# A change to a kernel

A Trainium2 kernel in raw Bass. Each change is traced through the code before it is run; then its result is given, and at the end why.

## The inputs

From the reference program:

~~~python
kernel_name = 'mk_adj_preln_d4_adj_r2_82f669'
~~~

The reference program's inputs, by name, type and shape:

~~~text
x: float32 [8, 1024, 128]
adj: int32 [8, 1024, 1024]
L0_gnn_W: float32 [256, 128]
L0_gnn_b: float32 [128]
L1_gnn_W: float32 [128, 128]
L1_gnn_a: float32 [256, 1]
L2_gnn_W: float32 [128, 128]
L2_gnn_b: float32 [128]
L2_gnn_a: float32 [4, 64]
L3_gnn_W: float32 [128, 128]
L3_gnn_a: float32 [256, 1]
~~~

## The kernel

This version passes the check below. Parts that the changes do not touch are left out, as marked.

~~~python
from contextlib import ExitStack
import concourse.bass as bass
from concourse import mybir
P = 128
F32 = mybir.dt.float32
BF16 = mybir.dt.bfloat16
I32 = mybir.dt.int32
U32 = mybir.dt.uint32
ALU = mybir.AluOpType
ACT = mybir.ActivationFunctionType
AX = mybir.AxisListType
S = 25
EPS = 1e-5
SLOPE = 0.2
RSQRT_SEED = 0x5F3759DF
STEEP = 2.0 ** 100
class Chain:
    def __init__(self, eng, sem):
        self.eng, self.sem, self.n = eng, sem, 0
    def __call__(self, ins):
        self.n += 1
        return ins.then_inc(self.sem, 1)
    def settle(self, n=None):
        self.eng.wait_ge(self.sem, self.n if n is None else n)
    def restart(self):
        self.settle()
        self.eng.sem_clear(self.sem)
        self.n = 0
def graph_layers(nc, x, adj, w0, b0, w1, a1, w2, b2, a2, w3, a3, out):
    B, N, C = x.shape
    T = N // P
    HEADS = [0, 1, a2.shape[0], 1]
    HM = max(HEADS)
    G0 = [0, 0, 1, 1 + HM]
    NG = sum(HEADS)
    GROUPS = [0, 1, 2, 1]
    A0 = [0, 0, T, 3 * T]
    NA = 4 * T
    QUAD = 4
    Q = N // QUAD
    KV = 8 * ((S + 7) // 8)
    SLOTS = 3
    ROWS = N + 1
    CH = 2
    TC = T // CH
    assert C == P and N % P == 0 and T == 8 and HM == 4 and B % 2 == 0
    H0_TURNS = (3, 5)
    def width(layer):
        return C // HEADS[layer] + 1
    def second_group(layer, i):
        if layer != 2 or not -1 <= i < T - 1:
            return []
        return [(HM // 2 + q // T, q % T) for q in range(2 * i + 3 if i >= 0 else 0, min(2 * i + 5, 2 * T))]
    ALONE = T // 2
    def shared(k, t):
        return k != G0[2] or t < ALONE
    def rough_count(k, t):
        return k * T - (k > G0[2]) * (T - ALONE) + t + 1
    NR = rough_count(NG - 1, T - 1)
    LISTS = {
        (1, -1): (3, 2), (1, 0): (4, 3), (1, 3): (5, 4), (2, -1): (6, 5), (2, 8): (7, 6), (3, -1): (None, 7),
        (3, 2): (8, None), (3, 4): (9, 8), (3, 6): (10, 9),
    }
    MAXIMA = {(1, -1): 0, (1, 5): 1, (2, 0): 2, (2, 12): 3, (3, -1): 4, (3, 0): 5, (3, 3): 6, (3, 7): 7}
    TURNS = {(1, -1): 4, (1, 1): 5, (1, 5): 6, (1, 7): 7, (3, 1): 8, (3, 3): 9, (3, 5): 10, (3, 7): 11}
    CODES = {(1, -1): 3, (1, 0): 4, (1, 3): 5, (2, -1): 6, (2, 8): 7, (3, 2): 8, (3, 4): 9, (3, 6): 10}
    HALF_NORMS = ((1, 6), (2, 12))
    EARLY = 3
    def ahead(b, t, more2):
        return [(b + 1 + t // T, t % T)] if t < T or more2 else []
    table = nc.dram_tensor("h0_table", (B * ROWS, C), F32).ap()
    table_v = table.rearrange("(b r) c -> b r c", r=ROWS)
    x_v = x.rearrange("b (t p) c -> b p t c", p=P)
    out_v = out.rearrange("b (t p) c -> b p t c", p=P)
    adj_v = adj.rearrange("b (t p) n -> b t p n", p=P)
    with ExitStack() as ctx:
        def sb(name, shape, dt=F32):
            return ctx.enter_context(nc.sbuf_tensor(name, shape, dt))
        def ps(name, shape, dt=F32):
            return ctx.enter_context(nc.psum_tensor(name, shape, dt))
        def sem(name):
            return ctx.enter_context(nc.semaphore(name))
        ident = sb("ident", [P, P])
        ident_bf = sb("ident_bf", [P, P], BF16)
        ones = sb("ones", [P, P])
# ... lines 86 to 91 left out
        b0_row = sb("b0_row", [1, C])
        wr = [None] + [sb(f"wr{l}", [P, C + 3 * HEADS[l]]) for l in (1, 2, 3)]
        wa1 = [None] + [sb(f"wa1_{l}", [P, HEADS[l], P]) for l in (1, 2, 3)]
        b2_all = sb("b2_all", [P, C + 3 * HM])
        b2_col = sb("b2_col", [P, 1])
# ... lines 97 to 107 left out
        near = sb("near", [P, KV * QUAD])
        index = sb("index", [P, T, KV], U32)
        idle = sb("idle", [1, 2])
        gathered = sb("gathered", [P, SLOTS, S * C])
        agg = sb("agg", [P, T, C])
        x_next = sb("x_next", [P, T, C])
        xc = sb("xc", [P, T, C])
        h = sb("h", [P, T, C])
        hT = sb("hT", [P, N])
        stats = sb("stats", [P, T, 6])
        meanvar_one = sb("meanvar_one", [P, T, 2])
        meanvar = sb("meanvar", [P, B, T, 2])
        var = sb("var", [P, B, T])
        root = sb("root", [P, B, T])
# ... lines 122 to 147 left out
        room = edges[:, :, :, :].bitcast(F32).rearrange("p h t n -> p (h t n)")
        x_all = room[:, 0:B * T * C].rearrange("p (b t c) -> p b t c", b=B, t=T)
        h_all = room[:, B * T * C:2 * B * T * C].rearrange("p (b t c) -> p b t c", b=B, t=T)
        b2_row = aggT[0:1, 2 * P:2 * P + C + 3 * HM]
        w_turned = (hT[:, C:2 * C], hT[:, 2 * C:3 * C])
        ps_mask = ps("ps_mask", [P, T, P], BF16)
        ps_x = ps("ps_x", [P, 2, 512])
        ps_s = ps("ps_s", [P, 2, 512])
        ps_acc = ps("ps_acc", [P, 2, 512])
        ps_small = ps("ps_small", [P, 512])
        ps_code = ps_small[:, 512 - Q:512]
        ps_w = [ps_acc[:, 0, :], ps_acc[:, 1, :]]
        ps_wa = [ps_s[:, 0, :], ps_acc[:, 0, :], ps_acc[:, 1, :]]
        def s1_row(g):
            return (ps_s, ps_x)[g % 2][:, :, :]
        weights_in = sem("weights_in")
        consts_ready = sem("consts_ready")
        diag_ready = sem("diag_ready")
        wprep_ps = sem("wprep_ps")
        wprep_sb = sem("wprep_sb")
        weights_ready = sem("weights_ready")
        all_loaded = [sem("all_loaded0"), sem("all_loaded1")]
        x_loaded = sem("x_loaded")
        h0_loaded = sem("h0_loaded")
        table_stored = sem("table_stored")
        rows_stored = [sem("rows_stored0"), sem("rows_stored1")]
        adj_loaded = sem("adj_loaded")
        gather_done = [sem(f"gather_done{k}") for k in range(SLOTS)]
        chain_done = sem("chain_done")
        adj_cast = sem("adj_cast")
        mask_ps = sem("mask_ps")
        mask_next_ready = sem("mask_next_ready")
        mask_ready = sem("mask_ready")
        codes_ps = sem("codes_ps")
        codes_used = sem("codes_used")
        index_ready = sem("index_ready")
        idle_done = sem("idle_done")
        gather_free = sem("gather_free")
        norm_ready = sem("norm_ready")
        h_ready = sem("h_ready")
        turned_ps = sem("turned_ps")
        turned_sb = sem("turned_sb")
        sage_ps = sem("sage_ps")
        sage_used = sem("sage_used")
        wh_ps = sem("wh_ps")
        wh_sb = sem("wh_sb")
# ... lines 194 to 217 left out
        def _(sp):
            def load(dst, src):
                sp.dma_start(dst, src, allow_slow_non_contiguous=True).then_inc(weights_in, 16)
            def load_adj(b, t):
                if not (isinstance(b, int) and b * T + t == 0):
                    sp.wait_ge(adj_cast, b * T + t)
                sp.dma_start(adj_in[:, :], adj_v[b, t]).then_inc(adj_loaded, 16)
            def table_rows(b):
                return table_v[b, 0:N, :].rearrange("(t p) c -> p t c", p=P)
            def store_half(b, half):
                ts = slice(half * T // 2, (half + 1) * T // 2)
                sp.wait_ge(x_done, 2 * b + half + 1)
                sp.dma_start(out_v[b][:, ts, :], xc[:, ts, :]).then_inc(rows_stored[half], 16)
            def turn(b, more, more2):
                if more:
                    for t in range(EARLY + 3, T + EARLY + 3):
                        if t == T + EARLY - 1:
                            sp.wait_ge(turned_ps, 10 * (b + 1))
                            sp.dma_start(h[:, :, :], table_rows(b + 1)).then_inc(h0_loaded, 16)
                        for at in ahead(b, t, more2):
                            load_adj(*at)
                        if t == T + EARLY + 1:
                            store_half(b, 0)
                        if t == EARLY + 3:
                            sp.wait_ge(sage_used, 2 * b + 2)
                            sp.dma_start(x_next[:, :, :], x_v[b + 1]).then_inc(x_loaded, 16)
                else:
                    store_half(b, 0)
                store_half(b, 1)
            for g in range(2):
                for b in range(g * B // 2, (g + 1) * B // 2):
                    sp.dma_start(x_all[:, b], x_v[b]).then_inc(all_loaded[g], 16)
                if g == 0:
                    load_adj(0, 0)
            sp.wait_ge(consts_ready, 3)
            for half in range(2):
                bs = slice(half * B // 2, (half + 1) * B // 2)
                sp.dma_start(table_v[bs, N, :], aggT[bs, N - C:N]).then_inc(rows_stored[half], 16)
            for t in range(1, 4):
                load_adj(0, t)
            for b in range(B):
                sp.wait_ge(h_ready, T * (b + 1))
                sp.dma_start(table_rows(b), h_all[:, b]).then_inc(table_stored, 16)
            load(w0_sb[:, :, :], w0.rearrange("(s k) o -> k s o", k=P))
            load(b0_row[:, :], b0.rearrange("(a n) -> a n", a=1))
            load(b2_row[:, 0:C], b2.rearrange("(a n) -> a n", a=1))
            load(b2_col[:, :], b2.rearrange("(n a) -> n a", a=1))
            load(wr[1][:, 0:C], w1)
            load(wr[3][:, 0:C], w3)
            load(hT[:, 0:C], w2)
            for l, a in ((1, a1), (3, a3)):
                for s in range(2):
                    load(aggT[:, 2 * l + s:2 * l + s + 1], a[s * C:(s + 1) * C, :])
            D = C // HM
            for s in range(2):
                for g in range(HM):
                    load(aggT[g * D:(g + 1) * D, 16 + s * HM + g:17 + s * HM + g],
                         a2[g, s * D:(s + 1) * D].rearrange("(d a) -> d a", a=1))
            sp.dma_start(x_next[:, :, :], x_v[0]).then_inc(x_loaded, 16)
            sp.wait_ge(table_stored, 16 * B)
            sp.dma_start(h[:, :, :], table_rows(0)).then_inc(h0_loaded, 16)
            for t in range(4, T):
                load_adj(0, t)
            for t in range(EARLY + 3):
                load_adj(1, t)
            with sp.Fori(0, B - 2) as b:
                turn(b, True, True)
            turn(B - 2, True, False)
            turn(B - 1, False, False)
            for half in range(2):
                sp.wait_ge(rows_stored[half], 16 + 16 * B)
        @block.gpsimd
        def _(pool):
            nc.gpsimd.iota(code_base[:, :], pattern=[[-16, Q]], base=16 * Q, channel_multiplier=0,
                           allow_small_or_imprecise_dtypes=True).then_inc(diag_ready, 1)
            nc.gpsimd.memset(idle[:, :], 0.0).then_inc(diag_ready, 1)
            pool.wait_ge(diag_ready, 2)
            pool.wait_ge(consts_ready, 2)
            for m in (ident_bf, ident):
                nc.gpsimd.affine_select(out=m[:, :], in_=m[:, :], compare_op=ALU.not_equal, fill=1.0, base=0,
                                        pattern=[[-1, P]], channel_multiplier=1).then_inc(diag_ready, 1)
            nc.gpsimd.memset(quad_bits[:, :], 0.0).then_inc(diag_ready, 1)
            for k in range(QUAD):
                pool.wait_ge(diag_ready, 5 + k)
                nc.gpsimd.affine_select(out=quad_bits[:, :], in_=quad_bits[:, :], compare_op=ALU.not_equal,
                                        fill=float(8 >> k), base=-k, pattern=[[-QUAD, P // QUAD]],
                                        channel_multiplier=1).then_inc(diag_ready, 1)
            for half in range(2):
                pool.wait_ge(rows_stored[half], 16)
            pool.wait_ge(table_stored, 16 * B)
            with pool.Fori(0, B) as b:
                for t in range(T):
                    pool.wait_ge(index_ready, b * T + t + 1)
                    nc.gpsimd.tensor_tensor(idle[:, 1:2], idle[:, 0:1], idle[:, 0:1], ALU.add)\
                      .then_inc(idle_done, 1)
                    pool.wait_ge(gather_free, 1)
                    pool.wait_ge(gather_free, b * T + t + (t < 2))
                    pool.wait_ge(idle_done, b * T + t + 1)
                    for k in range(S):
                        nc.gpsimd.indirect_dma_start(
                            out=gathered[:, t % SLOTS, k * C:(k + 1) * C], out_offset=None, in_=table,
                            in_offset=bass.IndirectOffsetOnAxis(ap=index[:, t, k:k + 1], axis=0),
                        ).then_inc(gather_done[t % SLOTS], 16)
        @block.vector
        def _(dve):
            step = Chain(dve, chain_done)
            def row_stats(src, t):
                step(nc.vector.bn_stats(out=stats[:, t, :], in_=src[:, t, :]))
            def invert(bs, ts=slice(0, T)):
                v, r, q = var[:, bs, ts], rstd[:, bs, ts], root[:, bs, ts]
                step(nc.vector.tensor_scalar(v, meanvar[:, bs, ts, 1], EPS, None, ALU.add))
                step.settle()
                step(nc.vector.tensor_scalar(q.bitcast(I32), v.bitcast(I32), 1, None, ALU.logical_shift_right))
                step.settle()
                step(nc.vector.tensor_scalar(r.bitcast(I32), q.bitcast(I32), -1.0, float(RSQRT_SEED),
                                             ALU.mult, ALU.add))
                step.settle()
                for _ in range(3):
                    step(nc.vector.tensor_tensor(q, r, r, ALU.mult))
                    step.settle()
                    step(nc.vector.scalar_tensor_tensor(out=q, in0=q, scalar=-0.5, in1=v,
                                                        op0=ALU.mult, op1=ALU.mult))
                    step.settle()
                    step(nc.vector.scalar_tensor_tensor(out=r, in0=q, scalar=1.5, in1=r,
                                                        op0=ALU.add, op1=ALU.mult))
                    step.settle()
                nc.vector.scalar_tensor_tensor(out=shift[:, bs, ts], in0=meanvar[:, bs, ts, 0], scalar=-1.0, in1=r,
                                               op0=ALU.mult, op1=ALU.mult).then_inc(norm_ready, 1)
            def norm(tiles):
                step.settle()
                for t in tiles:
                    step(nc.vector.bn_aggr(out=meanvar[:, 0, t, :], in_=stats[:, t, :]))
                step.settle()
                invert(slice(0, 1), slice(tiles[0], tiles[-1] + 1))
            def largest(*pairs):
                done = [step.n for _ in pairs]
# ... lines 354 to 365 left out
            def list_parts(quads_of, neighbours_of):
                pairs = []
                step.settle()
                if neighbours_of:
                    b, t = neighbours_of
                    dve.wait_ge(codes_used, b * T + t + 1)
                    step(nc.vector.tensor_scalar(quad_up[:, :], top_int[:, :], 4, None, ALU.logical_shift_right))
                    up_done = step.n
                    step(nc.vector.tensor_tensor(
                        bits[:, :, :], top_int[:, :].unsqueeze(2).to_broadcast([P, KV, QUAD]),
                        bit_of[:, :].unsqueeze(1).to_broadcast([P, KV, QUAD]), ALU.bitwise_and))
                    near_v = near[:, :].rearrange("p (k q) -> p k q", q=QUAD)
                    step.settle(up_done)
                    step(nc.vector.scalar_tensor_tensor(
                        out=near_v, in0=quad_up[:, :].unsqueeze(2).to_broadcast([P, KV, QUAD]), scalar=float(QUAD),
                        in1=place[:, :].unsqueeze(1).to_broadcast([P, KV, QUAD]), op0=ALU.mult, op1=ALU.subtract))
                    near_done = step.n
                if quads_of:
                    b, t = quads_of
                    dve.wait_ge(codes_ps, b * T + t + 1)
                    step(nc.vector.scalar_tensor_tensor(out=codes[:, :], in0=ps_code, scalar=0.0,
                                                        in1=code_base[:, :], op0=ALU.is_gt, op1=ALU.mult))
                    pairs.append((codes, top))
                if neighbours_of:
                    step.settle(near_done)
                    step(nc.vector.scalar_tensor_tensor(out=near_v, in0=bits[:, :, :], scalar=0.0, in1=near_v,
                                                        op0=ALU.is_gt, op1=ALU.mult))
                    pairs.append((near, top_near))
                if quads_of:
                    step.settle(step.n - (1 if neighbours_of else 0))
                    step(nc.vector.tensor_tensor(codes[:, :], codes[:, :], ps_code, ALU.add))
                largest(*pairs)
                if quads_of:
                    nc.vector.tensor_copy(top_int[:, :], top[:, :]).then_inc(codes_used, 1)
                if neighbours_of:
                    t = neighbours_of[1]
                    nc.vector.tensor_scalar(index[:, t, :], top_near[:, :], -1.0, first_row[:, 0:1],
                                            ALU.mult, ALU.add).then_inc(index_ready, 1)
            def next_rows():
                step.settle()
                step(nc.vector.tensor_scalar(first_row[:, :], first_row[:, :], float(ROWS), None, ALU.add))
                step.settle()
            def take_maximum(b, t):
                of_slot = len(range(t % SLOTS, T, SLOTS))
                dve.wait_ge(gather_done[t % SLOTS], b * (16 * S * of_slot) + 16 * S * (t // SLOTS + 1))
                nc.vector.tensor_reduce(agg[:, t, :], gathered[:, t % SLOTS, :].rearrange("p (k c) -> p c k", k=S),
                                        AX.X, ALU.max).then_inc(gather_free, 1)
            def beside(b, layer, i, more2):
                if (layer, i) in MAXIMA:
                    take_maximum(b + 1, MAXIMA[layer, i])
                if (layer, i) in LISTS:
                    quads_of, neighbours_of = ([] if t is None else ahead(b, t, more2) for t in LISTS[layer, i])
                    if LISTS[layer, i][1] == T and neighbours_of:
                        next_rows()
                    if quads_of or neighbours_of:
                        list_parts(*(at[0] if at else None for at in (quads_of, neighbours_of)))
            def attention(b, layer, more, more2):
                H, D1 = HEADS[layer], width(layer)
                D = D1 - 1
                HT = T * H
# ... lines 426 to 429 left out
                def small(tile):
                    return tile[:, 0:HT].rearrange("p (t h) -> p t h", h=H)
                def mark_edges(g, tiles):
                    k = G0[layer] + g
                    for t in tiles:
                        dve.wait_ge(rough_ready, b * NR + rough_count(k, t if shared(k, t) else ALONE - 1))
                        if shared(k, t):
                            ins = nc.vector.tensor_tensor(edges[:, g, t, :], edges[:, g, t, :], mask[:, t, :], ALU.min)
                        else:
                            ins = nc.vector.scalar_tensor_tensor(
                                out=edges[:, g, t, :], in0=s1_row(k).rearrange("p a n -> p (a n)"),
                                scalar=minus_s2[:, t, g:g + 1], in1=mask[:, t, :],
                                op0=ALU.is_gt, op1=ALU.mult)
                        ins.then_inc(edges_ready, 1)
                dve.wait_ge(wh_sb, b * 24 + 8 * layer)
                if layer == 2:
                    step(nc.vector.tensor_tensor(wh[:, :, :], wh[:, :, :],
                                                 b2_all[:, :].unsqueeze(1).to_broadcast([P, T, C + 3 * H]), ALU.add))
                    step.settle()
                nc.vector.tensor_reduce(top_s2[:, 0:H], s2.rearrange("p t h -> p h t"), AX.X, ALU.max)\
                  .then_inc(top_ready, 1)
                nc.vector.tensor_scalar(small(s2_steep), minus_s2, -STEEP, None, ALU.mult).then_inc(steep_ready, 1)
                dve.wait_ge(top_turned, m + 1)
                step(nc.vector.tensor_reduce(top_row[0:H, :], ps_small[0:H, 0:P], AX.X, ALU.max))
                step.settle()
                nc.vector.tensor_scalar(top_diag[0:H, 0:H], ident[0:H, 0:H], top_row[0:H, 0:1], None, ALU.mult)\
                  .then_inc(top_diag_ready, 1)
                dve.wait_ge(top_spread, m + 1)
                step(nc.vector.tensor_copy(top_all[:, 0:H], ps_small[:, 0:H]))
                step.settle()
# ... lines 460 to 462 left out
                step.settle()
                nc.vector.tensor_scalar(t_neg[:, 0:HT], t_all[:, 0:HT], 0.0, None, ALU.min).then_inc(exp_in_ready, 1)
                nc.vector.tensor_scalar(t_pos[:, 0:HT], t_all[:, 0:HT], 0.0, None, ALU.max).then_inc(exp_in_ready, 1)
                dve.wait_ge(exp_ready, 2 * m + 1)
                step(nc.vector.tensor_scalar(f2n[:, 0:HT], f2[:, 0:HT], -1.0, None, ALU.mult))
                step.settle()
                cv = cols[:, 0:HT * 2 * D1].rearrange("p (t h s d) -> p t h s d", h=H, s=2, d=D1)
                whv = wh[:, :, 0:C].rearrange("p t (h d) -> p t h d", d=D)
                W = TC * H * 2 * D1
# ... lines 472 to 485 left out
                for c in range(CH):
                    dve.wait_ge(hi_ready, b * (3 * CH) + CH * (layer - 1) + c + 1)
                    nc.vector.tensor_tensor(cols[:, c * W:(c + 1) * W], cols[:, c * W:(c + 1) * W],
                                            part[:, 0, c * W:(c + 1) * W], ALU.subtract).then_inc(rest_ready, 1)
                if layer == 2:
                    mark_edges(0, range(0, 1))
                for c in range(CH):
                    dve.wait_ge(mid_ready, b * (3 * CH) + CH * (layer - 1) + c + 1)
                    dve.wait_ge(rest_ready, b * (3 * CH) + CH * (layer - 1) + c + 1)
                    step(nc.vector.tensor_tensor(part[:, 2, c * W:(c + 1) * W], cols[:, c * W:(c + 1) * W],
                                                 part[:, 1, c * W:(c + 1) * W], ALU.subtract))
                    step.settle()
                    nc.vector.tensor_scalar(
                        npart[:, :, c * W // 2:(c + 1) * W // 2].rearrange("p k (q d) -> p k q d", d=D1),
                        part[:, :, c * W:(c + 1) * W].rearrange("p k (q s d) -> p k q s d", s=2, d=D1)[:, :, :, 1, :],
                        -1.0, None, ALU.mult).then_inc(nparts_ready, 1)
                mark_edges(0, range(int(layer == 2), T))
                HG = H // GROUPS[layer]
                for g in range(1, HG):
                    mark_edges(g, range(T))
                for i in range(GROUPS[layer] * T):
# ... lines 507 to 515 left out
                    n = b * NA + A0[layer] + i
                    dve.wait_ge(acc_used, n + 1)
                    step.settle()
                    if layer == 3 and i == T // 2 + 1:
                        dve.wait_ge(x_done, 2 * b + 1)
                    pair = halves[:, i % 4 - 1:i % 4 + 1, :, 0:HG * D1]
                    nc.vector.tensor_tensor(numer[:, :, 0:HG * D1], pair[:, :, 0, :], pair[:, :, 1, :], ALU.add)\
                      .then_inc(pairs_used, 1)
                    dve.wait_ge(pairs_used, b * (NA // 2) + (A0[layer] + i + 1) // 2)
                    nv = numer[:, :, 0:HG * D1].rearrange("p k (h d) -> p k h d", d=D1)
                    step(nc.vector.reciprocal(rden[:, :, 0:HG], nv[:, :, :, D]))
# ... lines 527 to 538 left out
                    else:
                        for k in range(2):
                            for g in range(HG):
                                xs = xc[:, t - 1 + k, (g0 + g) * D:(g0 + g + 1) * D]
                                ins = nc.vector.scalar_tensor_tensor(
                                    out=xs, in0=numer[:, k, g * D1:g * D1 + D], scalar=rden[:, k, g:g + 1], in1=xs,
                                    op0=ALU.mult, op1=ALU.add)
                                if layer == 3 and k and i % (T // 2) == T // 2 - 1:
                                    ins.then_inc(x_done, 1)
# ... lines 548 to 555 left out
            def add_elu(b, pair):
                dve.wait_ge(elu_ready, b * (T // 2) + pair + 1)
                step.settle()
                xs = xc[:, 2 * pair:2 * pair + 2, :]
                step(nc.vector.scalar_tensor_tensor(out=xs, in0=y_neg[:, :, :], scalar=-1.0, in1=xs,
                                                    op0=ALU.add, op1=ALU.add))
                step.settle()
                for k in range(2):
                    row_stats(xc, 2 * pair + k)
            def turn(b, more, more2):
                dve.wait_ge(x_loaded, b * 16 + 16)
                for half in range(2):
                    tiles = range(half * 4, half * 4 + 4)
                    ts = slice(half * 4, half * 4 + 4)
                    dve.wait_ge(sage_ps, 2 * b + half + 1)
                    dve.wait_ge(rows_stored[half], b * 16 + 16)
                    nc.vector.scalar_tensor_tensor(
                        out=xc[:, ts, :], in0=ps_s[:, half, :].rearrange("p (t c) -> p t c", c=C), scalar=0.0,
                        in1=x_next[:, ts, :], op0=ALU.max, op1=ALU.add).then_inc(sage_used, 1)
                    dve.wait_ge(sage_used, 2 * b + half + 1)
                    for t in tiles:
                        row_stats(xc, t)
                    norm(tiles)
                for layer in (1, 2, 3):
                    if layer > 1:
                        norm(range(T // 2, T))
                    if more:
                        beside(b, layer, -1, more2)
                    attention(b, layer, more, more2)
            nc.vector.memset(ident[:, :], 0.0).then_inc(consts_ready, 1)
            nc.vector.memset(ident_bf[:, :], 0.0).then_inc(consts_ready, 1)
            nc.vector.memset(aggT[:, 16:N], 0.0).then_inc(consts_ready, 1)
            nc.vector.memset(first_row[:, :], float(N)).then_inc(gather_free, 2)
            step(nc.vector.memset(ones[:, :], 1.0))
            for k in range(QUAD):
                step(nc.vector.memset(bit_of[:, k:k + 1], 8 >> k))
                step(nc.vector.memset(place[:, k:k + 1], float(k)))
            step.restart()
            for g in range(2):
                dve.wait_ge(all_loaded[g], 16 * (B // 2))
                with dve.Fori(g * B // 2, (g + 1) * B // 2) as b:
                    for t in range(T):
                        step(nc.vector.bn_stats(out=stats[:, t, :], in_=x_all[:, b, t, :]))
                    step.settle()
                    for t in range(T):
                        step(nc.vector.bn_aggr(out=meanvar_one[:, t, :], in_=stats[:, t, :]))
                    step.settle()
                    step(nc.vector.tensor_copy(meanvar[:, b, :, :], meanvar_one[:, :, :]))
                    step.restart()
                invert(slice(g * B // 2, (g + 1) * B // 2))
                step.restart()
            dve.wait_ge(diag_ready, 1)
            dve.wait_ge(gather_free, 2)
            list_parts((0, 0), None)
            list_parts((0, 1), (0, 0))
            for n, l in enumerate((1, 3, 2)):
                H = HEADS[l]
                if l == 2:
                    dve.wait_ge(wprep_ps, 5)
                    step(nc.vector.tensor_copy(wr[2][:, 0:C], ps_x[:, 0, 0:C]))
                    step(nc.vector.tensor_copy(b2_row[:, C:C + 2 * H], ps_wa[2][0:1, 64:64 + 2 * H]))
                    step.settle()
                    nc.vector.scalar_tensor_tensor(
                        out=b2_row[:, C + 2 * H:C + 3 * H], in0=b2_row[:, C:C + H], scalar=-1.0,
                        in1=b2_row[:, C + H:C + 2 * H], op0=ALU.mult, op1=ALU.subtract).then_inc(wprep_sb, 1)
                    dve.wait_ge(wprep_ps, 6)
                    step(nc.vector.tensor_copy(b2_all[:, :], ps_x[:, 1, 0:C + 3 * H]))
                else:
                    dve.wait_ge(wprep_ps, 2 * n + 1)
                    nc.vector.tensor_copy(w_turned[n], ps_x[:, n, 0:C]).then_inc(wprep_sb, 1)
                    dve.wait_ge(wprep_ps, 2 * n + 2)
                step(nc.vector.tensor_copy(wr[l][:, C:C + 2 * H], ps_wa[n][:, 0:2 * H]))
                step(nc.vector.tensor_scalar(wr[l][:, C + 2 * H:C + 3 * H], ps_wa[n][:, H:2 * H],
                                             -1.0, None, ALU.mult))
                step.settle()
                for g in range(H):
                    nc.vector.tensor_scalar(wa1[l][:, g, :], ones[:, :], wr[l][:, C + g:C + g + 1], None,
                                            ALU.mult).then_inc(weights_ready, 1)
            for t in range(2, 4):
# ... lines 635 to 644 left out
            take_maximum(0, T - 1)
            step.restart()
            with dve.Fori(0, B - 2) as b:
                turn(b, True, True)
                step.restart()
            turn(B - 2, True, False)
            turn(B - 1, False, False)
        @block.scalar
        def _(act):
            def norm(src, dst, k, tiles):
                for t in tiles:
                    nc.scalar.activation(dst[:, t, :], src[:, t, :], ACT.Relu, bias=shift[:, k, t:t + 1],
                                         scale=rstd[:, k, t:t + 1]).then_inc(h_ready, 1)
            def cast_mask(b, t):
                n = b * T + t
                act.wait_ge(adj_loaded, b * (16 * T) + 16 * (t + 1))
                if not (isinstance(b, int) and n == 0):
                    act.wait_ge(mask_ps, n)
                nc.scalar.activation(adj_bf[:, :], adj_in[:, :], ACT.Copy).then_inc(adj_cast, 1)
            def keep_mask(b, t):
                act.wait_ge(mask_ps, b * T + t + 1)
                if not (isinstance(b, int) and b == 0):
                    act.wait_ge(mask_ready, (b - 1) * T + t + 1)
                nc.scalar.activation(mask_next[:, :, t * P:(t + 1) * P], ps_mask[:, :, :], ACT.Copy)\
                  .then_inc(mask_next_ready, 1)
            def keep_and_cast(b, t, more2):
                for at in ahead(b, t, more2):
                    keep_mask(*at)
                for at in ahead(b, t + 1, more2):
                    cast_mask(*at)
            def bring_forward(b, t):
                nc.scalar.activation(mask[:, :, t * P:(t + 1) * P], mask_next[:, :, t * P:(t + 1) * P], ACT.Copy)\
                  .then_inc(mask_ready, 1)
            def keep_turned(b, s, half, dst):
                act.wait_ge(turned_ps, b * 10 + 2 * s + half + 1)
                nc.scalar.activation(dst[:, half * 512:(half + 1) * 512], ps_x[:, half, :], ACT.Copy)\
                  .then_inc(turned_sb, 1)
            def rough_edges(b, k, tiles):
                layer = max(l for l in (1, 2, 3) if k >= G0[l])
                g = k - G0[layer]
                act.wait_ge(s1_ps, b * NG + k + 1)
                for t in tiles:
                    at = t * HEADS[layer] + g
                    nc.scalar.activation(edges[:, g, t, :], s1_row(k).rearrange("p a n -> p (a n)"), ACT.Relu,
                                         bias=s2_steep[:, at:at + 1], scale=STEEP).then_inc(rough_ready, 1)
            def attention(b, layer):
                H, D1 = HEADS[layer], width(layer)
                HT = T * H
                W = TC * H * 2 * D1
                if layer == 1:
                    act.wait_ge(norm_ready, b * 6 + 3)
                    norm(xc, h, 0, range(T // 2))
                keep_turned(b, layer + 1, 0, hT)
                act.wait_ge(norm_ready, b * 6 + 2 * layer + 2)
                norm(xc, h, 0, range(T // 2, T))
                keep_turned(b, layer + 1, 1, hT)
                for t in range(T):
                    act.wait_ge(wh_ps, b * 24 + 8 * (layer - 1) + t + 1)
                    nc.scalar.activation(wh[:, t, 0:C + 3 * H], ps_w[t % 2][:, 0:C + 3 * H], ACT.Copy)\
                      .then_inc(wh_sb, 1)
                act.wait_ge(steep_ready, b * 3 + layer)
                act.wait_ge(exp_in_ready, b * 6 + 2 * layer)
                nc.scalar.activation(f1[:, 0:HT], s2_rel[:, 0:HT], ACT.Exp)
                nc.scalar.activation(f2[:, 0:HT], s2_rel[:, 0:HT], ACT.Exp, scale=SLOPE)\
                  .then_inc(exp_ready, 1)
                for c in range(CH):
                    act.wait_ge(cols_ready, b * (3 * CH) + CH * (layer - 1) + c + 1)
                    nc.scalar.activation(part[:, 0, c * W:(c + 1) * W], cols[:, c * W:(c + 1) * W], ACT.Copy)\
                      .then_inc(hi_ready, 1)
# ... lines 714 to 716 left out
                for c in range(CH):
                    act.wait_ge(rest_ready, b * (3 * CH) + CH * (layer - 1) + c + 1)
                    nc.scalar.activation(part[:, 1, c * W:(c + 1) * W], cols[:, c * W:(c + 1) * W], ACT.Copy)\
                      .then_inc(mid_ready, 1)
# ... lines 721 to 725 left out
            def scale_halves(b, layer, i):
                H, D1 = HEADS[layer], width(layer)
                HG = H // GROUPS[layer]
                t, g0 = i % T, i // T * HG
                act.wait_ge(acc_ready, b * NA + A0[layer] + i + 1)
                if i >= 4 and i % 2 == 0:
                    act.wait_ge(pairs_used, b * (NA // 2) + (A0[layer] + i) // 2 - 1)
                acc = ps_acc[:, i % 2, 0:2 * HG * D1].rearrange("p (h s d) -> p h s d", h=HG, s=2)
                for g in range(HG):
# ... lines 735 to 739 left out
            def elu_exp(b, pair):
                act.wait_ge(y_neg_ready, b * (T // 2) + pair + 1)
                nc.scalar.activation(y_neg[:, :, :], y_neg[:, :, :], ACT.Exp).then_inc(elu_ready, 1)
            def turn(b, more, more2):
                keep_turned(b, 1, 1, aggT)
                for layer in (1, 2, 3):
                    for i in range(-1, GROUPS[layer] * T):
# ... lines 747 to 752 left out
                            rough_edges(b, G0[2] + g, [j])
                        scale_halves(b, layer, i)
                        if layer == 1 and i > 1 and i % 2:
                            elu_exp(b, i // 2 - 1)
                        if (layer, i - 1) in HALF_NORMS:
                            act.wait_ge(norm_ready, b * 6 + 2 * layer + 3)
                            norm(xc, h, 0, range(T // 2))
                        if more and layer == 3:
                            if i == 0:
                                act.wait_ge(mask_next_ready, b * T + 2 * T)
                            bring_forward(b + 1, i)
                            if i in H0_TURNS:
                                keep_turned(b + 1, 0, H0_TURNS.index(i), hT)
                    if layer == 1:
                        elu_exp(b, T // 2 - 1)
                if more:
                    keep_turned(b + 1, 1, 0, aggT)
            cast_mask(0, 0)
            for t in range(2):
                keep_mask(0, t)
                cast_mask(0, t + 1)
            for g in range(2):
                act.wait_ge(norm_ready, g + 1)
                with act.Fori(g * B // 2, (g + 1) * B // 2) as b:
                    norm(x_all[:, b], h_all[:, b], b, range(T))
            for t in range(2, T):
                keep_mask(0, t)
                cast_mask((t + 1) // T, (t + 1) % T)
            act.wait_ge(mask_next_ready, T)
            for t in range(T):
                bring_forward(0, t)
            for half in range(2):
                keep_turned(0, 0, half, hT)
            keep_mask(1, 0)
            cast_mask(1, 1)
            keep_turned(0, 1, 0, aggT)
            for t in range(1, EARLY + 1):
                keep_mask(1, t)
                cast_mask(1, t + 1)
            with act.Fori(0, B - 2) as b:
                turn(b, True, True)
            turn(B - 2, True, False)
            turn(B - 1, False, False)
        @block.tensor
        def _(pe):
            def turn_mask(b, t):
                n = b * T + t
                pe.wait_ge(adj_cast, n + 1)
                if not (isinstance(b, int) and n == 0):
                    pe.wait_ge(mask_next_ready, n)
                for j in range(T):
                    ins = nc.tensor.transpose(ps_mask[:, j, :], adj_bf[:, j * P:(j + 1) * P], ident_bf[:, :])
                ins.then_inc(mask_ps, 1)
            def make_codes(b, t):
                n = b * T + t
                pe.wait_ge(mask_next_ready, n + 1)
                if not (isinstance(b, int) and n == 0):
                    pe.wait_ge(codes_used, n)
                for j in range(T):
                    ins = nc.tensor.matmul(ps_code[:, j * (P // QUAD):(j + 1) * (P // QUAD)],
                                           mask_next[:, j, t * P:(t + 1) * P], quad_bits[:, :],
                                           start=True, stop=True)
                ins.then_inc(codes_ps, 1)
            def turn_features(b, s, half, src, norms=None):
                if s:
                    pe.wait_ge(turned_sb, b * 10 + 2 * s + half - 1)
                for t in range(4 * half, 4 * half + 4):
                    if norms is not None:
                        pe.wait_ge(h_ready, norms + t + 1)
                    ins = nc.tensor.transpose(ps_x[:, half, t % 4 * P:(t % 4 + 1) * P], src[:, t, :], ident[:, :])
                ins.then_inc(turned_ps, 1)
            def turn_early(b, k):
                if k == 0:
                    pe.wait_ge(h0_loaded, b * 16 + 16)
                if k == 2:
                    pe.wait_ge(gather_free, b * T + T // 2 + 2)
                turn_features(b, k // 2, k % 2, (h, h, agg)[k])
            def sage_part(s, t, src, stop):
                o = ps_s[:, t // 4, t % 4 * P:(t % 4 + 1) * P]
                return nc.tensor.matmul(o, src[:, t * P:(t + 1) * P], w0_sb[:, s, :], start=False, stop=stop,
                                        skip_group_check=True)
            def sage_bias():
                for t in range(T):
                    nc.tensor.matmul(ps_s[:, t // 4, t % 4 * P:(t % 4 + 1) * P], ones[0:1, :], b0_row[:, :],
                                     start=(t % 4 == 0), stop=False, skip_group_check=True)
            def sage_h(b):
                pe.wait_ge(turned_sb, b * 10 + 2)
                for t in range(T):
                    sage_part(0, t, hT, stop=False)
            def sage(b):
                pe.wait_ge(gather_free, b * T + T + 2)
                turn_features(b, 1, 1, agg)
                for half in range(2):
                    pe.wait_ge(turned_sb, b * 10 + 3 + half)
                    for t in range(4 * half, 4 * half + 4):
                        ins = sage_part(1, t, aggT, stop=(t % 4 == 3))
                    ins.then_inc(sage_ps, 1)
            def beside(b, layer, i, more2):
                if (layer, i) in CODES:
                    if i == 0:
                        pe.wait_ge(exp_in_ready, b * 6 + 2 * layer)
                    for at in ahead(b, CODES[layer, i], more2):
                        make_codes(*at)
                if (layer, i) in TURNS:
                    for at in ahead(b, TURNS[layer, i], more2):
                        turn_mask(*at)
            def attention(b, layer, more, more2):
                H, D1 = HEADS[layer], width(layer)
                m = b * 3 + (layer - 1)
                WW = C + 3 * H
                def spread_s1(g):
                    k = G0[layer] + g
                    for half in range(2):
                        ins = nc.tensor.matmul(s1_row(k)[:, half, :], wa1[layer][:, g, :],
                                               hT[:, half * 512:(half + 1) * 512], start=True, stop=True)
                    ins.then_inc(s1_ps, 1)
# ... lines 869 to 895 left out
                WJ = 2 * H * D1
                HG = H // GROUPS[layer]
# ... lines 898 to 925 left out
            def turn(b, more, more2):
                sage(b)
                for layer in (1, 2, 3):
                    if more:
                        beside(b, layer, -1, more2)
                    attention(b, layer, more, more2)
                if more:
                    turn_early(b + 1, 2)
                    sage_h(b + 1)
# ... lines 935 to 971 left out
_INS = ['x', 'adj', 'L0_gnn_W', 'L0_gnn_b', 'L1_gnn_W', 'L1_gnn_a', 'L2_gnn_W', 'L2_gnn_b', 'L2_gnn_a', 'L3_gnn_W',
        'L3_gnn_a']
_OUTS = [((8, 1024, 128), 'float32')]
def kernel(**inputs):
# ... lines 976 to 981 left out
    for name in _INS:
        a = _np.ascontiguousarray(inputs[name])
        arrays[f"in_{name}_dram"] = a
        args.append(nc.dram_tensor(f"in_{name}_dram", a.shape, _mybir.dt.from_np(a.dtype), kind="ExternalInput").ap())
    for i, (shape, dtype) in enumerate(_OUTS):
        dt = _mybir.dt.from_np(_np.dtype(dtype))
        args.append(nc.dram_tensor(f"out_{i}_dram", shape, dt, kind="ExternalOutput").ap())
# ... lines 989 to 993 left out
~~~

## The check

Each version is built for the chip and then run in the instruction-level simulator with its race detector on. The run must end, and the outputs must be finite and agree with the reference within bounds. A version can fail by a data race, a semaphore race, a deadlock, NaN or inf, wrong values, a read of memory that it has not written, or a refusal by the build. The simulator fills memory that was never written with NaN and refuses most reads of bytes that still belong to an earlier tile. The race detector takes semaphore waits and drains, with what follows from them, as order. Queue order serves between TensorE's matmuls and transposes, except in the row-tile case below; on another engine it does not order a compute instruction's write after an earlier compute instruction's read, whatever the distance. It also counts as data races, when nothing orders them, two engines on one PSUM bank and 32-partition quadrant, reads included; two matmuls from different row tiles of one tiling mode into one bank and quadrant; and two Pool instructions in which different Q7 cores both read or both write the same 16 partitions, the cores being counted from each operand's start partition. A wait on an engine's compute instruction covers its earlier compute instructions. Most reads of SBUF or PSUM bytes last written under another tensor's name are refused, padding included.

## Change 1, to the kernel above

~~~diff
--- before.py
+++ after.py
@@ -61,7 +61,7 @@
         (1, -1): (3, 2), (1, 0): (4, 3), (1, 3): (5, 4), (2, -1): (6, 5), (2, 8): (7, 6), (3, -1): (None, 7),
         (3, 2): (8, None), (3, 4): (9, 8), (3, 6): (10, 9),
     }
-    MAXIMA = {(1, -1): 0, (1, 5): 1, (2, 0): 2, (2, 12): 3, (3, -1): 4, (3, 0): 5, (3, 3): 6, (3, 7): 7}
+    MAXIMA = {(1, -1): 0, (1, 5): 1, (2, 0): 2, (2, 9): 3, (3, -1): 4, (3, 0): 5, (3, 3): 6, (3, 7): 7}
     TURNS = {(1, -1): 4, (1, 1): 5, (1, 5): 6, (1, 7): 7, (3, 1): 8, (3, 3): 9, (3, 5): 10, (3, 7): 11}
     CODES = {(1, -1): 3, (1, 0): 4, (1, 3): 5, (2, -1): 6, (2, 8): 7, (3, 2): 8, (3, 4): 9, (3, 6): 10}
     HALF_NORMS = ((1, 6), (2, 12))
@@ -166,10 +166,10 @@
         wprep_ps = sem("wprep_ps")
         wprep_sb = sem("wprep_sb")
         weights_ready = sem("weights_ready")
-        all_loaded = [sem("all_loaded0"), sem("all_loaded1")]
+        all_loaded = [sem("first_loaded"), sem("others_loaded")]
         x_loaded = sem("x_loaded")
         h0_loaded = sem("h0_loaded")
-        table_stored = sem("table_stored")
+        table_stored = [sem("first_stored"), sem("others_stored")]
         rows_stored = [sem("rows_stored0"), sem("rows_stored1")]
         adj_loaded = sem("adj_loaded")
         gather_done = [sem(f"gather_done{k}") for k in range(SLOTS)]
@@ -244,20 +244,23 @@
                 else:
                     store_half(b, 0)
                 store_half(b, 1)
-            for g in range(2):
-                for b in range(g * B // 2, (g + 1) * B // 2):
-                    sp.dma_start(x_all[:, b], x_v[b]).then_inc(all_loaded[g], 16)
-                if g == 0:
+            def store_table(b):
+                sp.wait_ge(h_ready, T * (b + 1))
+                sp.dma_start(table_rows(b), h_all[:, b]).then_inc(table_stored[min(b, 1)], 16)
+            for b in range(B):
+                sp.dma_start(x_all[:, b], x_v[b]).then_inc(all_loaded[min(b, 1)], 16)
+                if b == 0:
                     load_adj(0, 0)
             sp.wait_ge(consts_ready, 3)
             for half in range(2):
                 bs = slice(half * B // 2, (half + 1) * B // 2)
                 sp.dma_start(table_v[bs, N, :], aggT[bs, N - C:N]).then_inc(rows_stored[half], 16)
-            for t in range(1, 4):
-                load_adj(0, t)
-            for b in range(B):
-                sp.wait_ge(h_ready, T * (b + 1))
-                sp.dma_start(table_rows(b), h_all[:, b]).then_inc(table_stored, 16)
+            load_adj(0, 1)
+            load_adj(0, 2)
+            store_table(0)
+            load_adj(0, 3)
+            for b in range(1, B):
+                store_table(b)
             load(w0_sb[:, :, :], w0.rearrange("(s k) o -> k s o", k=P))
             load(b0_row[:, :], b0.rearrange("(a n) -> a n", a=1))
             load(b2_row[:, 0:C], b2.rearrange("(a n) -> a n", a=1))
@@ -274,7 +277,7 @@
                     load(aggT[g * D:(g + 1) * D, 16 + s * HM + g:17 + s * HM + g],
                          a2[g, s * D:(s + 1) * D].rearrange("(d a) -> d a", a=1))
             sp.dma_start(x_next[:, :, :], x_v[0]).then_inc(x_loaded, 16)
-            sp.wait_ge(table_stored, 16 * B)
+            sp.wait_ge(table_stored[0], 16)
             sp.dma_start(h[:, :, :], table_rows(0)).then_inc(h0_loaded, 16)
             for t in range(4, T):
                 load_adj(0, t)
@@ -302,22 +305,27 @@
                 nc.gpsimd.affine_select(out=quad_bits[:, :], in_=quad_bits[:, :], compare_op=ALU.not_equal,
                                         fill=float(8 >> k), base=-k, pattern=[[-QUAD, P // QUAD]],
                                         channel_multiplier=1).then_inc(diag_ready, 1)
+            def gather(b, t, rows):
+                pool.wait_ge(index_ready, b * T + t + 1)
+                nc.gpsimd.tensor_tensor(idle[:, 1:2], idle[:, 0:1], idle[:, 0:1], ALU.add)\
+                  .then_inc(idle_done, 1)
+                pool.wait_ge(gather_free, 1)
+                pool.wait_ge(gather_free, b * T + t + (t < 2))
+                pool.wait_ge(idle_done, b * T + t + 1)
+                for k in range(S):
+                    nc.gpsimd.indirect_dma_start(
+                        out=gathered[:, t % SLOTS, k * C:(k + 1) * C], out_offset=None, in_=rows,
+                        in_offset=bass.IndirectOffsetOnAxis(ap=index[:, t, k:k + 1], axis=0),
+                    ).then_inc(gather_done[t % SLOTS], 16)
             for half in range(2):
                 pool.wait_ge(rows_stored[half], 16)
-            pool.wait_ge(table_stored, 16 * B)
-            with pool.Fori(0, B) as b:
+            pool.wait_ge(table_stored[0], 16)
+            for t in range(T):
+                gather(0, t, table[0:ROWS, :])
+            pool.wait_ge(table_stored[1], 16 * (B - 1))
+            with pool.Fori(1, B) as b:
                 for t in range(T):
-                    pool.wait_ge(index_ready, b * T + t + 1)
-                    nc.gpsimd.tensor_tensor(idle[:, 1:2], idle[:, 0:1], idle[:, 0:1], ALU.add)\
-                      .then_inc(idle_done, 1)
-                    pool.wait_ge(gather_free, 1)
-                    pool.wait_ge(gather_free, b * T + t + (t < 2))
-                    pool.wait_ge(idle_done, b * T + t + 1)
-                    for k in range(S):
-                        nc.gpsimd.indirect_dma_start(
-                            out=gathered[:, t % SLOTS, k * C:(k + 1) * C], out_offset=None, in_=table,
-                            in_offset=bass.IndirectOffsetOnAxis(ap=index[:, t, k:k + 1], axis=0),
-                        ).then_inc(gather_done[t % SLOTS], 16)
+                    gather(b, t, table)
         @block.vector
         def _(dve):
             step = Chain(dve, chain_done)
@@ -590,24 +598,28 @@
             for k in range(QUAD):
                 step(nc.vector.memset(bit_of[:, k:k + 1], 8 >> k))
                 step(nc.vector.memset(place[:, k:k + 1], float(k)))
-            step.restart()
-            for g in range(2):
-                dve.wait_ge(all_loaded[g], 16 * (B // 2))
-                with dve.Fori(g * B // 2, (g + 1) * B // 2) as b:
-                    for t in range(T):
-                        step(nc.vector.bn_stats(out=stats[:, t, :], in_=x_all[:, b, t, :]))
-                    step.settle()
-                    for t in range(T):
-                        step(nc.vector.bn_aggr(out=meanvar_one[:, t, :], in_=stats[:, t, :]))
-                    step.settle()
-                    step(nc.vector.tensor_copy(meanvar[:, b, :, :], meanvar_one[:, :, :]))
-                    step.restart()
-                invert(slice(g * B // 2, (g + 1) * B // 2))
-                step.restart()
+            def table_stats(b):
+                for t in range(T):
+                    step(nc.vector.bn_stats(out=stats[:, t, :], in_=x_all[:, b, t, :]))
+                step.settle()
+                for t in range(T):
+                    step(nc.vector.bn_aggr(out=meanvar_one[:, t, :], in_=stats[:, t, :]))
+                step.settle()
+                step(nc.vector.tensor_copy(meanvar[:, b, :, :], meanvar_one[:, :, :]))
+                step.settle()
+            dve.wait_ge(all_loaded[0], 16)
+            table_stats(0)
+            invert(slice(0, 1))
             dve.wait_ge(diag_ready, 1)
             dve.wait_ge(gather_free, 2)
             list_parts((0, 0), None)
             list_parts((0, 1), (0, 0))
+            dve.wait_ge(all_loaded[1], 16 * (B - 1))
+            step.restart()
+            with dve.Fori(1, B) as b:
+                table_stats(b)
+                step.restart()
+            invert(slice(1, B))
             for n, l in enumerate((1, 3, 2)):
                 H = HEADS[l]
                 if l == 2:
@@ -771,10 +783,11 @@
             for t in range(2):
                 keep_mask(0, t)
                 cast_mask(0, t + 1)
-            for g in range(2):
-                act.wait_ge(norm_ready, g + 1)
-                with act.Fori(g * B // 2, (g + 1) * B // 2) as b:
-                    norm(x_all[:, b], h_all[:, b], b, range(T))
+            act.wait_ge(norm_ready, 1)
+            norm(x_all[:, 0], h_all[:, 0], 0, range(T))
+            act.wait_ge(norm_ready, 2)
+            with act.Fori(1, B) as b:
+                norm(x_all[:, b], h_all[:, b], b, range(T))
             for t in range(2, T):
                 keep_mask(0, t)
                 cast_mask((t + 1) // T, (t + 1) % T)
~~~

### Trace

1. Hunks in order.
- `MAXIMA`: tile 3's maximum moves from (2, 12) to (2, 9); touches `agg`, `gathered` slot 0, `gather_free`.
- Semaphores: `all_loaded` and `table_stored` are each a pair, batch 0 against batches 1 to 7.
- SP: x loads and table stores use `min(b, 1)`; `store_table(0)` comes before `load_adj(0, 3)`.
- SP: the load of `h` for batch 0 waits only for `table_stored[0]` at 16.
- Pool: batch 0 is unrolled, reading `table[0:ROWS, :]`; then a wait for `table_stored[1]` and a loop over 1..B-1.
- DVE: batch 0 statistics and `invert`, two `list_parts`, then the rest; chain restarts move.
- ACT: `norm` of batch 0 after `norm_ready` 1, the rest after 2.

2. Moved maximum. `take_maximum(b+1, 3)` waits for the second use of slot 0. Could DVE wait on a gather that waits on DVE? Gather 3 of batch b' waits for `gather_free` >= 8b'+3. The seed is 2 and earlier batches give 8b', so one maximum of b' is needed, and that is at (1, -1). Its index comes from `LISTS[(1, 0)] = (4, 3)`. Both precede (2, 9). Maxima order stays 0, 1, 2, 3, so the counts keep their meaning. The write of `agg[:, 3, :]` follows DVE's `sage_ps` wait, 2b+2 by the second half, after PE's reads of `agg`. PE needs four maxima at 8b'+6, unchanged. The call site of `beside` inside attention is left out; odd and even keys were both already present in the table.

3. Counts. `all_loaded[0]` gets 16 and `all_loaded[1]` 7*16 = 112 = `16 * (B - 1)`. The stores likewise give 16 and 112. Each wait demands the full total, so no partial DMA completion can satisfy it. `norm_ready` still reaches 2 before the turns; the first half norm makes 3, matching `b * 6 + 3`.

4. Chain on DVE. Setup leaves n = 9 with no restart. `table_stats(0)` adds 8, settles, adds 8, settles, adds 1 and settles at 26; `invert` adds 12. The memsets of `bit_of` and `place` are covered by those settles before `list_parts` reads them. Before the loop `step.restart()` settles and clears; each trip ends settled at 17 and cleared, so trips b = 1, 4 and 7 all start at 0. After the loop n = 0, hardware and Python agreeing, and `invert(slice(1, B))` counts to 12. All waits on `chain_done` are on DVE. Omitting the last restart only raises later counts.

5. Does `invert(slice(1, B))` touch bytes ACT reads for batch 0? It writes `var`, `root`, `rstd` and `shift` at batches 1..7, while ACT's `norm(..., 0, ...)` reads batch 0. Its bitcast operands are fp32 slices, contiguous after the batch index, so the bitcasts keep their form. `meanvar_one` is rewritten only after the copy settled. The unchained last instruction of `invert(slice(0, 1))` reads `meanvar[:, 0]`; the loop writes only b >= 1. Turn 0 rewrites batch 0 only after the gathers, which follow `norm_ready` 1 through ACT's `h_ready`, the store and Pool. That closes.

6. Start-up deadlock. SP: `load_adj(0, 1)` needs `adj_cast` 1 and `load_adj(0, 2)` needs 2. ACT casts 0, 1 and 2, keeping masks 0 and 1 between, then waits for `norm_ready` 1. DVE gives it from `all_loaded[0]` alone. ACT raises `h_ready` to 8 and SP stores batch 0. `load_adj(0, 3)` needs `adj_cast` 3, already given.

7. New edge: `norm_ready` 2 now follows `list_parts((0, 1), (0, 0))`, which waits for `codes_ps` 2. `make_codes(0, 1)` needs `mask_next_ready` 2 and `codes_used` 1. ACT has kept masks 0 and 1 before it blocks, and DVE gives `codes_used` 1 in the first list. What could go round? PE would have to place `turn_mask(0, 3)`, which needs a fourth cast behind ACT's norms, or a weight wait, before `make_codes(0, 1)`. PE's start-up sequence is left out. The printed DVE order constrains it partly: the first `wprep_sb` comes after these lists, so PE cannot wait for it ahead of code 1 in the passing version either. Nothing printed puts the cycle in place; a residual risk remains.

8. Pool's early gathers. Batch 0 indices are `-top_near + first_row` with `first_row` = 1024, so rows stay in 0..1024 and `ROWS` = 1025. The slice starts at offset 0 with the same row pitch. Rows 0..1023 come from the store counted by `table_stored[0]`; row 1024 comes from the zero-row DMA counted by `rows_stored`. Stores for b >= 1 touch rows from 1025 on, disjoint. Free waits for t = 0..3 are 1, 2, 2, 3, as before. From b = 1 the whole table is read after 112.

9. SP no longer waits for the other stores before `table_rows(b + 1)`. Is that DRAM read ordered after store 1? It waits for `turned_ps` >= 10, which includes layer 3's features. Those need DVE's layer norms, which DVE issues after `take_maximum(1, 0)` at (1, -1). That maximum waits for `gather_done[0]` of batch 1, and Pool issued that gather only after `table_stored[1]` >= 112. The chain covers all stores, later batches too.

10. `x_all` and `h_all` lie in `edges`: 2*8*8*128*4 = 65536 bytes per partition. Before, every store had landed before any gather. Now gathers for batch 0 may run while stores 1..7 still read `h_all`. Who writes `edges` first? ACT's `rough_edges` waits for `s1_ps`, and both norms feeding that (`norm_ready` 3 and 4) come before `take_maximum(1, 0)`; those norms alone do not help. But its bias is `s2_steep`, and ACT's attention waits for `steep_ready` >= b*3+layer before its exponentials. DVE's `steep_ready` increment lies inside attention, after `beside(b, 1, -1, ...)` and hence after the maximum of step 9. The calls in the left-out ACT lines cannot be placed exactly, but the bias they read exists only after that increment, and the printed `steep_ready` wait comes first in attention. DVE's own `mark_edges` is later still. ACT's old reads of `x_all` are ordered too: SP waited on `h_ready` before each store, and the chain returns to ACT.

11. Other reused bytes. `aggT` and `hT` hold weight columns; ACT overwrites them after `turned_ps` waits, and by the printed part PE's weight work precedes those turns (the exact PE line is left out). The zero-row source `aggT[bs, N - C:N]` is covered by Pool's `rows_stored` wait before any gather and so before `aggT` is filled. `h` is first written by the SP load after store 0. `ps_small` keeps its `codes_ps` / `codes_used` handshake. No operand changes engine or memory kind.

12. Weighing. Counts, chain restarts and the gather slice close. The riskiest access is the first write of `edges` over `h_all` while late stores read it; `take_maximum(b + 1, MAXIMA[layer, i])` at (1, -1), ahead of `steep_ready`, closes it. The remaining doubt is PE's left-out start-up order against the new `norm_ready` 2 edge, which would be a deadlock. The forecast is a pass.

Verdict before the run: it passes the check (chance of passing: 84 in 100).

### Result

The version passed the check.

## Why change 1 passed

A near version deadlocked:

~~~text
DeadlockException: Deadlock detected!
simulate(): machine quiescent with 43 timeline(s) still parked — deadlock:
  core 0 I-1834: parked on SemWait { wait: SyncWait { sync_type: semaphore, id: 103, ant_name: Some("wprep_ps"), wait_mode: sem_ge_imm, wait_value: Some(1), wait_reg: None }, receive_overhead_ns: 7 }
  core 0 I-289: parked on SemWait { wait: SyncWait { sync_type: semaphore, id: 110, ant_name: Some("first_stored"), wait_mode: sem_ge_imm, wait_value: Some(16), wait_reg: None }, receive_overhead_ns: 8 }
[cut]
~~~

From that version to this one:

~~~diff
--- before.py
+++ after.py
@@ -257,6 +257,6 @@
                 sp.dma_start(table_v[bs, N, :], aggT[bs, N - C:N]).then_inc(rows_stored[half], 16)
             load_adj(0, 1)
+            load_adj(0, 2)
             store_table(0)
-            load_adj(0, 2)
             load_adj(0, 3)
             for b in range(1, B):
~~~

The change makes SP wait for batch 0's normalised rows while it is still feeding adjacency tiles, and this is where it could most easily have broken. `store_table(0)` waits for `h_ready` 8. ACT gives that only after its opening loop, which for t = 1 runs `cast_mask(0, 2)` and waits for `adj_loaded` 48. That count needs three adjacency loads. Here `load_adj(0, 2)` is queued before the store, and its own `adj_cast` 2 comes from casts 0 and 1, so ACT reaches the norm and the store can go.

The near version puts the store first. SP waits for `h_ready` 8, ACT waits for `adj_loaded` 48, and the load that would supply it stands behind SP's wait. The message shows the consequences. One instruction, likely Pool's, is parked on `first_stored` 16. Another, likely DVE's, is parked on `wprep_ps` 1, since the weight loads also stand behind SP's store. The SP and ACT waits themselves are not in the printed part of the message.

The deciding rule comes from the code: each queue waits in order, so a load must precede any wait that depends on it.

On a chip. No chip run of this version is shown, and a pass in the simulator leaves that open.

The trace in hindsight. The forecast was right. Step 6 decided it: it places loads 1 and 2 before the store, follows ACT through casts 0, 1 and 2, and reaches `h_ready` 8. 

Steps 2, 7, 10 and 11 leaned partly on left-out lines. The pass settles step 7's doubt about PE's start-up order in the simulator. The near version supports it too: if its `wprep_ps` 1 wait is DVE's, both lists and the second `norm_ready` were already issued while ACT was stuck before its third cast. The pass also leaves no race reported over `edges` and `h_all`, as step 10 argued. Step 12 named that overlap as riskiest, whereas the near version's run points at the start-up order that step 6 had closed.

To carry over. When a store that waits on another engine's result is moved forward among loads on one queue, count how many of those loads that engine consumes before it produces the result, and check that all of them are queued ahead of the wait.
